# A change to a kernel

A Trainium2 kernel in raw Bass for eight cores. Each change is traced through the code before it is run; then its result is given, and at the end why.

## The inputs

From the reference program:

~~~python
kernel_name = 'mk_prb_d1_jaxref_1024_b3e958'
def setup_inputs(seed: int = 0):
    np.random.seed(seed)
    _w = jnp.asarray
    def _L0_attn_setup():
        import jax, jax.numpy as jnp
        import numpy as np
        EMBED_DIM = 1024
        NUM_HEADS = 16
        HEAD_DIM = EMBED_DIM // NUM_HEADS
        key = jax.random.key(seed)
        k1, k2, k3 = jax.random.split(key, 3)
        B, S, E = (2, 2048, EMBED_DIM)
        x = jax.random.normal(k1, (B, S, E), dtype=jnp.float32)
        w_qkv = jax.random.normal(k2, (3 * E, E), dtype=jnp.float32) * (1.0 / np.sqrt(E))
        w_out = jax.random.normal(k3, (E, E), dtype=jnp.float32) * (1.0 / np.sqrt(E))
        return {'x': x, 'w_qkv': w_qkv, 'w_out': w_out}
    _L0_attn_in = _L0_attn_setup()
    def _L0_ffn_setup():
        import jax, jax.numpy as jnp
        import numpy as np
        B, S, D, H, E, K = (4, 2048, 1024, 4096, 4, 2)
        key = jax.random.key(seed)
        ks = jax.random.split(key, 7)
        s1 = 1.0 / np.sqrt(D)
        s2 = 1.0 / np.sqrt(H)
        return {'x': jax.random.normal(ks[0], (B, S, D), jnp.float32), 'w1': jax.random.uniform(ks[1], (E, D, H), jnp.float32, -s1, s1), 'b1': jax.random.uniform(ks[2], (E, H), jnp.float32, -s1, s1), 'w2': jax.random.uniform(ks[3], (E, H, D), jnp.float32, -s2, s2), 'b2': jax.random.uniform(ks[4], (E, D), jnp.float32, -s2, s2), 'wr': jax.random.uniform(ks[5], (D, E), jnp.float32, -s1, s1), 'br': jax.random.uniform(ks[6], (E,), jnp.float32, -s1, s1)}
    _L0_ffn_in = _L0_ffn_setup()
    _d = {
        "L0_attn_x": _L0_attn_in["x"],
        "L0_attn_w_qkv": _L0_attn_in["w_qkv"],
        "L0_attn_w_out": _L0_attn_in["w_out"],
        "L0_ffn_w1": _L0_ffn_in["w1"],
        "L0_ffn_b1": _L0_ffn_in["b1"],
        "L0_ffn_w2": _L0_ffn_in["w2"],
        "L0_ffn_b2": _L0_ffn_in["b2"],
        "L0_ffn_wr": _L0_ffn_in["wr"],
        "L0_ffn_br": _L0_ffn_in["br"],
    }
    _x0 = _d["L0_attn_x"]
    _d["L0_attn_x"] = jax.random.normal(jax.random.fold_in(jax.random.key(seed), 1), (8, 2048, 1024), dtype=_x0.dtype)
    del _x0
    return _d
~~~

## The kernel

This version passes the check below. Parts that the changes do not touch are left out, as marked.

~~~python
import contextlib
import numpy as np
import concourse.bass as bass
import concourse.mybir as mybir
from concourse.bass_utils import run_bass_kernel_spmd
F32 = mybir.dt.float32
BF16 = mybir.dt.bfloat16
I32 = mybir.dt.int32
AF = mybir.ActivationFunctionType
ALU = mybir.AluOpType
AX = mybir.AxisListType
S = 2048
D = 1024
NE = 4
HID = 4096
NTS = 16
NDC = 8
NPAIR = 8
CAP = 1152
ENGINES = ("sync", "gpsimd", "tensor", "vector", "scalar")
class _Plan:
    def __init__(self):
        self.blocks = [{e: [] for e in ENGINES}]
        self.conds = {}
    def brk(self, cond=None):
        self.blocks.append({e: [] for e in ENGINES})
        if cond is not None:
            self.conds[len(self.blocks) - 1] = cond
    def emit(self, eng, fn):
        self.blocks[-1][eng].append(fn)
    def run(self, nc):
# ... lines 32 to 35 left out
            def body(e, ops):
                if cond is None:
                    for f in ops:
                        f(e)
                else:
                    with e.If(cond(e)):
                        for f in ops:
                            f(e)
# ... lines 44 to 49 left out
def build_nc():
    nc = bass.Bass("TRN2", target_bir_lowering=False)
    x_h = nc.dram_tensor("x", [S, D], F32, kind="ExternalInput")
    wqk_h = nc.dram_tensor("wqk", [NPAIR, 128, 2048], F32, kind="ExternalInput")
    wv_h = nc.dram_tensor("wv", [2, 128, 4096], F32, kind="ExternalInput")
    wo_h = nc.dram_tensor("wo", [128, 8192], F32, kind="ExternalInput")
    w1_h = nc.dram_tensor("w1", [NE, D, HID], F32, kind="ExternalInput")
    b1_h = nc.dram_tensor("b1", [NE, HID], F32, kind="ExternalInput")
    w2_h = nc.dram_tensor("w2", [NE, HID, D], F32, kind="ExternalInput")
    b2_h = nc.dram_tensor("b2", [NE, D], F32, kind="ExternalInput")
    wr_h = nc.dram_tensor("wrt", [NE, D], F32, kind="ExternalInput")
    br_h = nc.dram_tensor("br", [NE], F32, kind="ExternalInput")
    y_h = nc.dram_tensor("y", [S, D], F32, kind="ExternalOutput")
    xn_h = nc.dram_tensor("xn_tm", [S, D], BF16, kind="Internal")
    base = (nc.sbuf_base + 31) // 32 * 32
    def at(name, shape, dt, off):
        return nc.alloc_sbuf_tensor_at(name, shape, dt, offset=base + off)
    top = [0]
    def small(name, shape, dt=F32):
        size = 2 if dt == BF16 else 4
        for s in shape[1:]:
            size *= s
        t = at(name, shape, dt, top[0])
        top[0] += (size + 31) // 32 * 32
        return t
# ... lines 75 to 85 left out
    c0125 = small("c0125", [128, 1])
    cneg1 = small("cneg1", [128, 1])
    cm05 = small("cm05", [128, 1])
    br_bc = small("br_bc", [128, 4])
# ... lines 90 to 125 left out
    g2b = small("g2b", [128, 64], BF16)
    g3b = small("g3b", [128, 64], BF16)
    idx_sb = small("idx_sb", [128, 64], I32)
    gate_sb = small("gate_sb", [128, 64])
    SMALL = 14080
    assert top[0] <= SMALL, top[0]
    o_xn, o_v, o_g, o_qk = SMALL, SMALL + 32768, SMALL + 65536, SMALL + 81920
    o_p = o_qk + 16384
    o_cat = o_p + 24576
    o_wv = o_cat + 32768
    o_wp = o_wv + 16384
    o_xg = o_wp + 8192
    xn_fm = at("xn_fm", [128, NDC * S], BF16, o_xn)
    v_sb = at("v_sb", [128, NTS * NPAIR * 192], BF16, o_v)
    q_sb = [at(f"q{i}", [128, S], BF16, o_qk + 8192 * i) for i in range(2)]
    k_sb = [at(f"k{i}", [128, S], BF16, o_qk + 4096 + 8192 * i) for i in range(2)]
    p_sb = [at(f"p{i}", [128, 1024], BF16, o_p + 2048 * i) for i in range(3)]
    rcp = at("rcp", [128, 512], F32, o_p + 6144)
    coefT = at("coefT", [128, S], BF16, o_p + 20480)
    cat = at("cat", [128, NPAIR * S], BF16, o_cat)
    wv = [at(f"wv{i}", [128, 4096], BF16, o_wv + 8192 * i) for i in range(2)]
    wo = at("wo_sb", [128, 8192], BF16, o_wv)
    wp = [at(f"wp{i}", [128, 2048], BF16, o_wp + 4096 * i) for i in range(2)]
    wr_bc = at("wr_bc", [128, 4096], F32, o_xg)
    junk = at("junk", [128, 1024], BF16, o_xg + 16384)
    ohB = at("ohB", [128, 64 * 80], BF16, o_xg)
    ohA = [at(f"ohA{i}", [128, 2048], BF16, o_xg + 10240 + 4096 * i) for i in range(2)]
    xt_off = [o_wv + 8192 + 4096 * t for t in range(2)] + [o_p + 4096 * t for t in range(6)] + \
        [o_cat + 4096 * t for t in range(8)]
    xt = [at(f"xt{t}", [128, 2048], F32, xt_off[t]) if t % 2 == 0 else None for t in range(NTS)]
    xr = [at(f"xr{i}", [128, 1024], F32, o) for i, o in
          enumerate((o_wp, o_wp + 4096, o_p + 16384))]
    w1b = [at(f"w1b{i}", [128, 4096], BF16, o_xn + 8192 * i) for i in range(4)]
    h_sb = at("h_sb", [128, 16 * CAP], BF16, o_v)
    gacc = at("gacc", [128, 1024], F32, o_v + 36864)
    c8 = at("c8", [8, 1024], F32, o_p + 16384)
    cst = at("cst", [128, 1024], BF16, o_wp + 6144)
    dst4 = [at(f"dst{i}", [128, 1024], F32, o_cat + 36864 + 4096 * i) for i in range(4)]
    gw = at("gw", [128, 4096], BF16, o_v + 40960)
    w2b = [at(f"w2b{i}", [128, 4096], BF16, o_qk + 8192 * i) for i in range(4)]
    yacc = at("yacc", [128, 9 * 1024], F32, o_cat)
    xg = at("xg", [128, 8 * CAP], BF16, o_xg)
    xstA = [at(f"xstA{i}", [128, 1024], BF16, o_p + 8192 + 2048 * i) for i in range(4)]
    xstB = [at(f"xstB{i}", [128, 1024], BF16, o_cat + 36864 + 2048 * i) for i in range(9)]
    assert o_xg + 18432 <= nc.sbuf_top - base, (o_xg + 18432, nc.sbuf_top - base)
    def xtile(ts):
        return xt[ts - ts % 2][:, (ts % 2) * 1024:(ts % 2 + 1) * 1024]
    P01 = nc.alloc_psum_tensor("P01", [128, 1024], F32)
    P23 = nc.alloc_psum_tensor("P23", [128, 1024], F32)
    P45 = nc.alloc_psum_tensor("P45", [128, 1024], F32)
    P67 = nc.alloc_psum_tensor("P67", [128, 1024], F32)
    SB = [P01, P23]
    FB = [P67[:, 0:512], P67[:, 512:1024]]
    ctx = contextlib.ExitStack()
    names = ["SX", "SWR", "SWO", "SXN", "SB2", "ST", "SV", "SS", "SG", "SXT", "SGW"]
    for pre, n in (("SXD", 8), ("SWV", 2), ("SWQ", 2), ("SXR", 3), ("SY", 3), ("SA", 2),
                   ("SGA", 9), ("SWA", 4), ("SWB", 4), ("SCD", 4)):
        names += [f"{pre}{i}" for i in range(n)]
    sem = {n: ctx.enter_context(nc.semaphore(n)) for n in names}
    C = {n: 0 for n in sem}
    P = _Plan()
    def W(eng, s, v):
        if v > 0:
            P.emit(eng, lambda e, s=s, v=v: e.wait_ge(sem[s], v))
    def I(eng, s, fn, n=1):
        if n >= 16 and C[s] > 0:
            W(eng, s, C[s])
        C[s] += n
        v = C[s]
        P.emit(eng, lambda e, fn=fn, s=s, n=n: fn(e).then_inc(sem[s], n))
        return v
    def E(eng, fn):
        P.emit(eng, fn)
    def VD(fn):
        E("vector", fn)
        E("vector", lambda v: v.drain())
    for j in range(8):
        I("sync", f"SXD{j}", lambda e, j=j: e.dma_start(
            xt[2 * j][:].rearrange("p (t d) -> p t d", d=1024),
            x_h.ap()[j * 256:(j + 1) * 256, :].rearrange("(t p) d -> p t d", p=128)), 16)
        if j == 0:
            v_b1 = I("sync", "SX", lambda e: e.dma_start(
                b1st[:].rearrange("r (k c) -> r k c", k=4),
                b1_h.ap().rearrange("k (r c) -> r k c", r=32)), 16)
            v_wr = I("sync", "SX", lambda e: e.dma_start(
                wr_bc[0:1, :], wr_h.ap().rearrange("(a k) d -> a (k d)", a=1)), 16)
            v_br = I("sync", "SWR", lambda e: e.dma_start(
                br_bc[:], bass.AP(br_h, 0, [[0, 128], [1, 4]])), 16)
    v_wq = {}
    def load_wqk(hp):
        v_wq[hp] = I("gpsimd", f"SWQ{hp % 2}", lambda g: g.dma_start(wp[hp % 2][:], wqk_h.ap()[hp]), 16)
    def load_wv(i):
        I("gpsimd", f"SWV{i}", lambda g: g.dma_start(wv[i][:], wv_h.ap()[i]), 16)
    def _consts1(g):
        g.memset(ident[:], 1.0)
# ... lines 221 to 223 left out
        g.memset(cm05[:], -0.5)
        g.memset(cneg1[:], -1.0)
        g.memset(cneg8[:], -8.0)
        g.memset(c0125[:], 0.125)
# ... lines 228 to 281 left out
    guard = [("SS", v_wb[6]), ("SS", v_wb[7])]
# ... lines 283 to 291 left out
    def group(key, pre, mms, evict):
# ... lines 293 to 306 left out
        return gen()
    def qk_group(hp, tt, isq, eng="vector"):
        w = wp[hp % 2]
        dst = (q_sb if isq else k_sb)[hp % 2]
        o = 0 if isq else 128
        def pre():
            return [(f"SWQ{hp % 2}", v_wq[hp])] + [xn_ev[ts] for ts in range(tt * 4, tt * 4 + 4)]
# ... lines 314 to 317 left out
        def evict(bank, v):
            W("vector", "ST", v)
            e = I("vector", "SV", lambda d: d.tensor_copy(dst[:, tt * 512:(tt + 1) * 512], bank))
            (q_ev if isq else k_ev)[(hp, tt)] = ("SV", e)
            return ("SV", e)
        return group(("q" if isq else "k", hp, tt), pre, mms, evict)
    def v_group(half, ts, on_act):
        def pre():
            return [(f"SWV{half}", 16), xn_ev[ts]]
# ... lines 327 to 330 left out
        def evict(bank, v):
            dst = bass.AP(v_sb, (ts * NPAIR + half * 4) * 192,
                          [[NTS * NPAIR * 192, 128], [192, 4], [128, 2], [1, 64]])
            src = bank.rearrange("p (g h c) -> p g h c", g=4, h=2)
            if on_act:
                W("scalar", "ST", v)
                r = ("SS", I("scalar", "SS", lambda s: s.activation(dst, src, AF.Identity)))
            else:
                W("vector", "ST", v)
                r = ("SV", I("vector", "SV", lambda d: d.tensor_copy(dst, src)))
            v_ev[(half, ts)] = r
            return r
        return group(("v", half, ts), pre, mms, evict)
    def run_all(g):
        for _ in g:
            pass
    def logit(ts, k, half):
        if (ts, k, half) == (0, 0, 0):
            W("vector", "SS", v_wb[7])
            W("vector", "SWR", C["SWR"])
            W("vector", "SG", v_c2)
        if half == 0:
            E("vector", lambda v: v.drain())
        E("vector", lambda v: v.scalar_tensor_tensor(
            junk[:, half * 512:(half + 1) * 512], xtile(ts)[:, half * 512:(half + 1) * 512], mv[:, 2 * ts:2 * ts + 1],
            wr_bc[:, k * 1024 + half * 512:k * 1024 + (half + 1) * 512],
            ALU.subtract, ALU.mult,
            accum_out=lraw[:, half * 64 + ts * 4 + k:half * 64 + ts * 4 + k + 1]))
    xnb = [at(f"xnb{i}", [128, 1024], BF16, o_qk + 8192 + 2048 * i) for i in range(4)]
    def norm_stats(j):
        W("vector", f"SXD{j}", 16)
        for ts in (2 * j, 2 * j + 1):
# ... lines 363 to 368 left out
        for ts in (2 * j, 2 * j + 1):
# ... lines 370 to 372 left out
        sl = slice(2 * j, 2 * j + 2)
        E("vector", lambda v: v.drain())
        v_ng = I("vector", "SV", lambda v: v.tensor_scalar_mul(nmr_a[:, sl], mv3[:, sl, 0], -1.0))
        W("scalar", "SV", v_mv)
        E("scalar", lambda s: s.activation(std_a[:, sl], mv3[:, sl, 1], AF.Ln, bias=ceps[:, 0:1]))
        E("scalar", lambda s: s.drain())
        v_r = I("scalar", "SS", lambda s: s.activation(
            r_a[:, sl], std_a[:, sl], AF.Exp, scale=cm05[:, 0:1]))
        W("gpsimd", "SS", v_r)
        W("gpsimd", "SV", v_ng)
        return I("gpsimd", "SG", lambda g: g.tensor_tensor(
            nmr_a[:, sl], nmr_a[:, sl], r_a[:, sl], ALU.mult))
    def norm_rows(ts, v_nm):
        W("scalar", "SG", v_nm)
        if ts >= 4:
            W("scalar", "ST", v_tr[ts - 4])
            W("scalar", "SXN", 16 * (ts - 3))
        v_xn[ts] = I("scalar", "SS", lambda s: s.activation(
            xnb[ts % 4][:], xtile(ts), AF.Identity, bias=nmr_a[:, ts:ts + 1], scale=r_a[:, ts:ts + 1]))
        W("sync", "SS", v_xn[ts])
        if ts >= 1:
            W("sync", "SXN", C["SXN"])
        C["SXN"] += 16
        E("sync", lambda e: e.dma_start(
            xn_h.ap()[ts * 128:(ts + 1) * 128, :], xnb[ts % 4][:]).then_inc(sem["SXN"], 16))
    def transpose_in(ts):
        tb = SB[ts % 2]
        W("tensor", "SS", v_xn[ts])
        W("tensor", *trg[ts % 2])
        for dc in range(NDC):
            fn = (lambda t, dc=dc: t.matmul(
                tb[:, dc * 128:(dc + 1) * 128], xnb[ts % 4][:, dc * 128:(dc + 1) * 128],
                identb[:], start=True, stop=True))
            if dc < NDC - 1:
                E("tensor", fn)
            else:
                v_tr[ts] = I("tensor", "ST", fn)
    def transpose_out(ts):
        eng = "vector" if ts % 2 == 0 else "scalar"
        W(eng, "ST", v_tr[ts])
        dst = bass.AP(xn_fm, ts * 128, [[NDC * S, 128], [S, NDC], [1, 128]])
        src = SB[ts % 2][:].rearrange("p (c t) -> p c t", t=128)
        if ts % 2 == 0:
            xn_ev[ts] = ("SV", I("vector", "SV", lambda v: v.tensor_copy(dst, src)))
        else:
            xn_ev[ts] = ("SS", I("scalar", "SS", lambda s: s.activation(dst, src, AF.Identity)))
        trg[ts % 2] = xn_ev[ts]
    first_logits = [(ts, k, half) for ts in (0, 1, 2, 3, 8) for k in range(NE) for half in range(2)]
    for j in range(10):
# ... lines 422 to 433 left out
                run_all(v_group(0, ts, True))
            if j % 2 == 1:
                run_all(qk_group(0, (j - 3) // 2, False))
                run_all(qk_group(0, (j - 3) // 2, True))
        if j < 8:
            transpose_in(2 * j)
            transpose_in(2 * j + 1)
        for _ in range((0, 0, 4, 5, 5, 5, 5, 5, 5, 6)[j]):
            logit(*first_logits.pop(0))
        if j == 5:
            E("vector", lambda v: v.drain())
            v_t01 = I("vector", "SV", lambda v: v.memset(cnt[:, 0:1], 0.0))
            W("gpsimd", "SV", v_t01)
            load_wv(1)
    steps = [(hp, qt, kb) for hp in range(NPAIR) for qt in range(4) for kb in range(4 * qt + 4)]
    n_st = len(steps)
    v_qk, v_exp, v_msk, v_av = {}, {}, {}, {}
    v_mult = {}
    last_mult = [("SV", C["SV"])]
    W("scalar", "SV", C["SV"])
    W("scalar", "SG", v_c2)
    W("tensor", "SG", v_c2)
    W("vector", "SG", v_c2)
    W("vector", "SXN", C["SXN"])
    def geom(i):
        hp, qt, kb = steps[i]
        jd = max(kb - 4 * qt, 0)
        return hp, qt, kb, 128 * jd, 512 - 128 * jd
    def need(key):
        while key not in done:
            fill(1)
    def emit_qk(i):
        hp, qt, kb, qo, n = geom(i)
        need(("k", hp, kb // 4))
        need(("q", hp, qt))
        sb = SB[i % 2]
        if i >= 2:
            W("tensor", "SS", v_exp[i - 2])
        else:
            W("tensor", *trg[i % 2])
        if kb % 4 == 0:
            W("tensor", *k_ev[(hp, kb // 4)])
        if kb == 0:
            W("tensor", *q_ev[(hp, qt)])
        for h in range(2):
            fn = (lambda t, h=h: t.matmul(
                sb[:, h * 512:h * 512 + n],
                k_sb[hp % 2][h * 64:h * 64 + 64, kb * 128:(kb + 1) * 128],
                q_sb[hp % 2][h * 64:h * 64 + 64, qt * 512 + qo:(qt + 1) * 512],
                start=True, stop=True))
            if h == 0:
                E("tensor", fn)
            else:
                v_qk[i] = I("tensor", "ST", fn)
    def emit_exp(i):
        hp, qt, kb, qo, n = geom(i)
        W("scalar", "ST", v_qk[i])
        if i >= 3:
            W("scalar", "ST", v_av[i - 3])
        src = SB[i % 2][:].rearrange("p (h c) -> p h c", h=2)[:, :, 0:n]
        dst = p_sb[i % 3][:].rearrange("p (h c) -> p h c", h=2)[:, :, 0:n]
        v_exp[i] = I("scalar", "SS", lambda s: s.activation(
            dst, src, AF.Exp, bias=cneg8[:, 0:1], scale=c0125[:, 0:1]))
        if kb >= 4 * qt:
            W("vector", "SS", v_exp[i])
            d = p_sb[i % 3][:].rearrange("p (h c) -> p h c", h=2)[:, :, 0:128]
            m = bass.AP(tri_bf, 0, [[128, 128], [0, 2], [1, 128]])
            v_msk[i] = I("vector", "SV", lambda v: v.tensor_tensor(d, d, m, ALU.mult))
    def emit_av(i):
        hp, qt, kb, qo, n = geom(i)
        if i in v_msk:
            W("tensor", "SV", v_msk[i])
        else:
            W("tensor", "SS", v_exp[i])
        half = hp // 4
        need(("v", half, kb))
        W("tensor", *v_ev[(half, kb)])
        if kb == 0:
            W("tensor", *last_mult[0])
        st, sp = kb == 0, kb == 4 * qt + 3
        p = p_sb[i % 3]
        o = (kb * NPAIR + hp) * 192
        for h in range(2):
            fn = (lambda t, h=h: t.matmul(
                P45[:, h * 512 + qo:(h + 1) * 512], v_sb[:, o + h * 64:o + h * 64 + 128],
                p[:, h * 512:h * 512 + n], start=st, stop=sp))
            if h == 0:
                E("tensor", fn)
            else:
                v_av[i] = I("tensor", "ST", fn)
        if sp:
            W("scalar", "ST", v_av[i])
            W("scalar", *last_mult[0])
            E("scalar", lambda s: s.activation(rcp[0:64, :], P45[64:128, 0:512], AF.Ln))
            v_ln = I("scalar", "SS", lambda s: s.activation(rcp[64:128, :], P45[0:64, 512:1024], AF.Ln))
            W("scalar", "SS", v_ln)
            v_rx = I("scalar", "SS", lambda s: s.activation(rcp[:], rcp[:], AF.Exp, scale=cneg1[:, 0:1]))
            W("vector", "SS", v_rx)
            if dveq:
                E("vector", lambda v: v.drain())
            v_m = 0
            for h in range(2):
                r = slice(h * 64, h * 64 + 64)
                v_m = I("vector", "SV", lambda v, r=r, h=h: v.tensor_tensor(
                    cat[r, hp * S + qt * 512:hp * S + (qt + 1) * 512],
                    P45[r, h * 512:(h + 1) * 512], rcp[r, :], ALU.mult))
            v_mult[(hp, qt)] = v_m
            last_mult[0] = ("SV", v_m)
    fq = []
    popped = [0]
    def fill(n):
        while n > 0 and fq:
            try:
                next(fq[0])
                popped[0] += 1
                n -= 1
            except StopIteration:
                fq.pop(0)
        assert n <= 0 or not fq
    dveq = []
    for ts in (9, 10, 11, 12, 13, 14, 15, 4, 5, 6, 7):
        for k in range(NE):
            for half in range(2):
                dveq.append(lambda ts=ts, k=k, half=half: logit(ts, k, half))
    lgt3 = lgt[:].rearrange("p (t k) -> p t k", k=4)
    rt = {}
    def r_logits():
        E("vector", lambda v: v.drain())
        VD(lambda v: v.tensor_tensor(lgt[:], lraw[:, 0:64], lraw[:, 64:128], ALU.add))
        VD(lambda v: v.tensor_tensor(lgt3, lgt3, bass.AP(r_a, 0, [[16, 128], [1, 16], [0, 4]]), ALU.mult))
        VD(lambda v: v.tensor_tensor(lgt3, lgt3, bass.AP(br_bc, 0, [[4, 128], [0, 16], [1, 4]]), ALU.add))
    def r_max():
        VD(lambda v: v.tensor_reduce(m1a[:], lgt3, AX.X, ALU.max))
        v_d = I("vector", "SV", lambda v: v.tensor_tensor(
            g2a[:].rearrange("p (t k) -> p t k", k=4), lgt3,
            bass.AP(m1a, 0, [[16, 128], [1, 16], [0, 4]]), ALU.subtract))
        W("scalar", "SV", v_d)
        rt["ex"] = I("scalar", "SS", lambda s: s.activation(exa[:], g2a[:], AF.Exp))
    l_e = bass.AP(lgt, 0, [[64, 128], [4, 16], [1, 4], [0, 4]])
    l_j = bass.AP(lgt, 0, [[64, 128], [4, 16], [0, 4], [1, 4]])
    cmpa4 = cmpa[:].rearrange("p (t e j) -> p t e j", e=4, j=4)
    cmpb4 = cmpb[:].rearrange("p (t e j) -> p t e j", e=4, j=4)
    def r_cmp():
        E("vector", lambda v: v.tensor_tensor(cmpa4, l_j, l_e, ALU.is_gt))
        VD(lambda v: v.tensor_tensor(cmpb4, l_j, l_e, ALU.is_equal))
        VD(lambda v: v.tensor_tensor(cmpb4, cmpb4, bass.AP(lowt, 0, [[16, 128], [0, 16], [4, 4], [1, 4]]),
                                     ALU.mult))
        VD(lambda v: v.tensor_tensor(cmpa[:], cmpa[:], cmpb[:], ALU.add))
    def r_mask():
        VD(lambda v: v.tensor_reduce(cnt[:], cmpa[:].rearrange("p (q j) -> p q j", j=4), AX.X, ALU.add))
        VD(lambda v: v.tensor_single_scalar(mask2[:], cnt[:], 1.5, ALU.is_le))
    def r_gate():
        W("vector", "SS", rt["ex"])
        VD(lambda v: v.tensor_tensor(g2a[:], exa[:], mask2[:], ALU.mult))
        VD(lambda v: v.tensor_reduce(Sa[:], g2a[:].rearrange("p (t k) -> p t k", k=4), AX.X, ALU.add))
        VD(lambda v: v.reciprocal(rSa[:], Sa[:]))
    def r_gate2():
        VD(lambda v: v.tensor_tensor(
            agate[:].rearrange("p (t k) -> p t k", k=4), g2a[:].rearrange("p (t k) -> p t k", k=4),
            bass.AP(rSa, 0, [[16, 128], [1, 16], [0, 4]]), ALU.mult))
        coef3 = coef[:].rearrange("p (t k) -> p t k", k=8)
        E("vector", lambda v: v.memset(coef3[:, :, 4:8], 1.0))
        E("vector", lambda v: v.memset(coefT[:], 0.0))
        rt["coef"] = I("vector", "SV", lambda v: v.tensor_scalar(
            coef3[:, :, 0:4], agate[:].rearrange("p (t k) -> p t k", k=4), -1.0, 1.0, ALU.mult, ALU.add))
        fq.insert(1 if fq else 0, rank_group())
    def rank_group():
        def gen():
            bank_i[0] += bank_i[0] % 2
            bank_i[0] += 2
            W("tensor", *guard[0])
            W("tensor", *guard[1])
            W("tensor", "SV", rt["coef"])
            E("tensor", lambda t: t.matmul(FB[0][:, 0:64], tri[:], mask2[:], start=True, stop=True))
# ... lines 608 to 610 left out
            v_e = I("vector", "SV", lambda v: v.tensor_copy(totf[:], FB[1][:, 0:64]))
            guard[0] = guard[1] = ("SV", v_e)
            dveq[0:0] = [r_cum, r_slot, r_pos, r_hot, r_split] + [(lambda c=c: r_val(c)) for c in range(5)] + \
                [(lambda e_=e_, k=k: r_low(e_, k)) for e_ in range(NE) for k in range(4)]
            yield
        return gen()
    def r_cum():
        E("vector", lambda v: v.drain())
        E("vector", lambda v: v.tensor_copy(tid_f[:], tid_i[:]))
        VD(lambda v: v.tensor_copy(cumA[:], totf[:]))
        bufs = [cumA, cumB]
        for lev in range(4):
            d = 4 << lev
            src, dst = bufs[lev % 2], bufs[(lev + 1) % 2]
            E("vector", lambda v, src=src, dst=dst, d=d: v.tensor_copy(dst[:, 0:d], src[:, 0:d]))
            VD(lambda v, src=src, dst=dst, d=d: v.tensor_tensor(
                dst[:, d:64], src[:, d:64], src[:, 0:64 - d], ALU.add))
# ... lines 628 to 642 left out
    def r_pos():
        VD(lambda v: v.tensor_copy(posi[:], posf[:]))
        VD(lambda v: v.tensor_single_scalar(posi[:], posi[:], 7, ALU.arith_shift_right))
        VD(lambda v: v.tensor_copy(hib[:], posi[:]))
        VD(lambda v: v.scalar_tensor_tensor(lob[:], hib[:], -128.0, posf[:], ALU.mult, ALU.add))
        for tt in range(4):
            fq.insert(1 if fq else 0, coef_group(tt))
    def r_hot():
        W("vector", "SG", v_c2)
        VD(lambda v: v.tensor_tensor(
            hot[:].rearrange("p (q t) -> p q t", t=16), bass.AP(hib, 0, [[64, 128], [1, 64], [0, 16]]),
            bass.AP(iotb, 0, [[128, 128], [0, 64], [1, 16]]), ALU.is_equal))
    def r_split():
        VD(lambda v: v.tensor_copy(g1b[:], agate[:]))
        VD(lambda v: v.tensor_tensor(cumA[:], agate[:], g1b[:], ALU.subtract))
        VD(lambda v: v.tensor_copy(g2b[:], cumA[:]))
        VD(lambda v: v.tensor_tensor(cumB[:], cumA[:], g2b[:], ALU.subtract))
        VD(lambda v: v.tensor_copy(g3b[:], cumB[:]))
    def r_val(c):
        dst = bass.AP(ohB, c * 16, [[5120, 128], [80, 64], [1, 16]])
        src = hot[:].rearrange("p (q t) -> p q t", t=16)
        if c == 0:
            E("vector", lambda v: v.tensor_scalar(dst, src, tid_f[:, 0:1], None, ALU.mult))
        elif c == 1:
            E("vector", lambda v: v.tensor_tensor(
                bass.AP(ohB, c * 16, [[5120, 128], [320, 16], [80, 4], [1, 16]]),
                hot[:].rearrange("p (s e t) -> p s e t", e=4, t=16),
                bass.AP(iotb, 0, [[128, 128], [1, 16], [0, 4], [0, 16]]), ALU.mult))
        else:
            g = (g1b, g2b, g3b)[c - 2]
            E("vector", lambda v: v.tensor_tensor(
                dst, src, bass.AP(g, 0, [[64, 128], [1, 64], [0, 16]]), ALU.mult))
    v_oh = {}
    def r_low(e_, k):
        if k == 0:
            E("vector", lambda v: v.drain())
            if e_ >= 2:
                need(("oh", e_ - 2))
                W("vector", "ST", v_oh[e_ - 2])
        rt[("low", e_)] = I("vector", "SV", lambda v: v.tensor_tensor(
            ohA[e_ % 2][:, k * 512:(k + 1) * 512].rearrange("p (s m) -> p s m", m=128),
            bass.AP(iotb, 0, [[128, 128], [0, 4], [1, 128]]),
            bass.AP(lob, k * 16 + e_, [[64, 128], [4, 4], [0, 128]]), ALU.is_equal))
        if k == 3:
            fq.insert(1 if fq else 0, oh_group(e_))
    def oh_group(e_):
        def pre():
            return [("SV", rt[("low", e_)])]
# ... lines 691 to 694 left out
        def evict(bank, v):
            v_oh[e_] = v
            W("vector", "ST", v)
            E("vector", lambda d: d.drain())
            VD(lambda d: d.tensor_copy(cmpa[:, 0:80], bank[:, 0:80]))
            E("vector", lambda d: d.scalar_tensor_tensor(
                cmpa[:, 80:96], cmpa[:, 16:32], 128.0, cmpa[:, 0:16], ALU.mult, ALU.add))
            VD(lambda d: d.tensor_tensor(cmpa[:, 96:112], cmpa[:, 32:48], cmpa[:, 48:64], ALU.add))
            E("vector", lambda d: d.tensor_copy(idx_sb[:, e_ * 16:(e_ + 1) * 16], cmpa[:, 80:96]))
            rt["idx"] = I("vector", "SV", lambda d: d.tensor_tensor(
                gate_sb[:, e_ * 16:(e_ + 1) * 16], cmpa[:, 96:112], cmpa[:, 64:80], ALU.add))
            return ("SV", rt["idx"])
        return group(("oh", e_), pre, mms, evict)
    def coef_group(tt):
        def gen():
            b = bank_i[0] % 2
            bank_i[0] += 1
            W("tensor", *guard[b])
            W("tensor", "SV", rt["coef"])
            v_t = 0
# ... lines 715 to 723 left out
            v_e = I("vector", "SV", lambda v: v.tensor_copy(coefT[32:40, sl], coefT[0:8, sl]))
            guard[b] = ("SV", v_e)
            rt["coefT"] = v_e
            yield
        return gen()
    for f in (r_logits, r_max, r_cmp, r_mask, r_gate, r_gate2):
        dveq.append(f)
    v_xr, v_yst, v_oe = {}, {}, {}
    def load_xr(ts):
        b = ts % 3
        if ts >= 3:
            W("sync", f"SY{b}", v_yst[ts - 3])
        v_xr[ts] = I("sync", f"SXR{b}", lambda e: e.dma_start(
            xr[b][:], x_h.ap()[ts * 128:(ts + 1) * 128, :]), 16)
    def store_y(ts, e):
        W("sync", "SV", e)
        v_yst[ts] = I("sync", f"SY{ts % 3}", lambda s: s.dma_start(
            y_h.ap()[ts * 128:(ts + 1) * 128, :], xr[ts % 3][:]), 16)
        if ts + 3 < NTS:
            load_xr(ts + 3)
    def o_group(ts, half):
        def pre():
            return [("SWO", 16), ("SV", v_mult[(NPAIR - 1, ts // 4)])]
        mms = [lambda t, bank, ec=ec: t.matmul(
            bank, cat[:, ec * S + ts * 128:ec * S + (ts + 1) * 128],
            wo[:, ec * 1024 + half * 512:ec * 1024 + (half + 1) * 512],
            start=(ec == 0), stop=(ec == NDC - 1)) for ec in range(NDC)]
        def evict(bank, v):
            if half == 0:
                W("vector", f"SXR{ts % 3}", v_xr[ts])
            W("vector", "ST", v)
            e = I("vector", "SV", lambda d: d.tensor_tensor(
                xr[ts % 3][:, half * 512:(half + 1) * 512], bank,
                xr[ts % 3][:, half * 512:(half + 1) * 512], ALU.add))
            if half == 1:
                store_y(ts, e)
            return ("SV", e)
        return group(("o", ts, half), pre, mms, evict)
    w1v, w2v, xgv = {}, {}, {}
    def emit_w1(step, b):
        e_, u = divmod(step, 2)
        w1v[(step, b)] = I("gpsimd", f"SWA{b}", lambda g: g.dma_start(
            w1b[b][:].rearrange("p (dc hh) -> p dc hh", hh=512),
            w1_h.ap()[e_, :, u * 2048 + b * 512:u * 2048 + (b + 1) * 512]
            .rearrange("(dc p) hh -> p dc hh", p=128)), 16)
    def emit_w2(step, b):
        e_, u = divmod(step, 2)
        r0 = u * 2048 + b * 512
        w2v[(step, b)] = I("gpsimd", f"SWB{b}", lambda g: g.dma_start(
            w2b[b][:].rearrange("p (hc d2) -> p hc d2", d2=1024),
            w2_h.ap()[e_, r0:r0 + 512, :].rearrange("(hc p) d2 -> p hc d2", p=128)), 16)
    def gather(q, t, buf, free=0):
        W("gpsimd", "SXT", free)
        return I("gpsimd", f"SGA{t}", lambda g: g.indirect_dma_start(
            buf[:], None, xn_h.ap(), bass.IndirectOffsetOnAxis(idx_sb[:, q:q + 1], 0)), 16)
    def transpose_rows(t, buf, v_ga):
        W("sync", f"SGA{t}", v_ga)
        C["SXT"] += 16
        E("sync", lambda s: s.dma_start_transpose(
            bass.AP(xg, t * 128, [[8 * CAP, 128], [CAP, 8], [1, 128]]), buf[:]).then_inc(sem["SXT"], 16))
    pair_fill = {hp: [] for hp in range(NPAIR)}
    for hp in range(NPAIR - 1):
        a = []
        for tt in range(4):
            a += [qk_group(hp + 1, tt, False), qk_group(hp + 1, tt, True)]
        if hp < 4:
            vs = [v_group(1, ts, False) for ts in range(4 * hp, 4 * hp + 4)]
            a = [x for pr in zip(a[0::2], a[1::2], vs) for x in pr]
        pair_fill[hp] = [(x, 8) for x in a]
    def cost(i):
        hp, qt, kb, qo, n = geom(i)
        return 0.14 + 2 * n * 0.00095 + (2.0 if kb == 0 else 0.0)
    emit_qk(0)
    emit_qk(1)
    emit_exp(0)
    dacc = 0.0
    first_rows = list(range(9))
    o_early = [[0, 1], [2, 3], [4]]
    for i in range(n_st):
        hp, qt, kb = steps[i]
        if qt == 0 and kb == 0:
            while fq and hp > 0:
                fill(1)
            fq.extend(g for g, _ in pair_fill[hp])
            tot = sum(u for _, u in pair_fill[hp])
            cum, csum_ = 0.0, sum(cost(k) for k in range(i, i + 40))
            popped[0] = 0
            if hp < NPAIR - 2:
                W("gpsimd", "ST", C["ST"])
                load_wqk(hp + 2)
            if hp == 4:
                W("gpsimd", "ST", C["ST"])
                I("gpsimd", "SWO", lambda g: g.dma_start(wo[:], wo_h.ap()), 16)
            if hp == NPAIR - 1:
                W("gpsimd", "ST", C["ST"])
        if i + 2 < n_st:
            emit_qk(i + 2)
        if i + 1 < n_st:
            emit_exp(i + 1)
        cum += cost(i)
        if hp < NPAIR - 1:
            fill(max(0, int(round(tot * min(1.0, cum / (0.92 * csum_)))) - popped[0]))
        else:
            fill(3 if kb else 10)
        dacc += 1.25
        while dacc >= 1.0:
            dacc -= 1.0
            if dveq:
                dveq.pop(0)()
        emit_av(i)
        last = kb == 4 * qt + 3
        if hp == 4 and qt == 3 and kb == 8:
            assert not dveq and ("oh", NE - 1) in done
            W("gpsimd", "SV", rt["idx"])
            W("gpsimd", "SXN", C["SXN"])
        if hp == 5 and kb == 0 and qt != 1 and first_rows:
            W("gpsimd", "SXT", C["SXT"])
            W("gpsimd", "ST", v_av[i])
            for t in first_rows[:4]:
                transpose_rows(t, xstA[t % 4], gather(t, t, xstA[t % 4]))
            del first_rows[:4]
        if hp == NPAIR - 1 and last:
            if qt == 0:
                W("sync", "ST", C["ST"])
                W("sync", "SV", C["SV"])
                for ts in range(3):
                    load_xr(ts)
                emit_w1(0, 0)
                emit_w1(0, 1)
            if qt < 3:
                fq.extend(o_group(ts, half) for ts in o_early[qt] for half in range(2))
    xgv[0] = C["SXT"]
    while fq:
        fill(1)
    o_late = [ts for ts in range(NTS) if ts > o_early[2][-1]]
    W("gpsimd", "ST", C["ST"])
    W("gpsimd", *last_mult[0])
    emit_w1(0, 2)
    emit_w1(0, 3)
    for g_ in guard + last_mult:
        W("tensor", *g_)
    PH = [P45[:, 0:512], P45[:, 512:1024], P67[:, 0:512], P67[:, 512:1024]]
    PY = [P01, P23]
    def ffn(slot0, ntiles, first):
        n = 3 if ntiles % 3 == 0 else 2
        N = ntiles * 128 // n
        state = {"h": 0, "y": 0, "c": 0, "gw": 0, "ts": 0}
        geluv, evict, hblk, ylast = {}, {}, {}, {}
        def tile_q(e_, t):
            return e_ * 16 + slot0 // 128 + t
        def gathers(e_):
            return {t: gather(tile_q(e_, t), t, xstB[t], C["SXT"]) for t in range(ntiles)}
        def transposes(e_, v_ga):
            for t in range(ntiles):
                transpose_rows(t, xstB[t], v_ga[t])
            xgv[e_] = C["SXT"]
        def scatter(e_, t, v_st):
            W("gpsimd", "SV", v_st)
            if t == 0 and e_ > 0:
                W("gpsimd", "SA0", C["SA0"])
                W("gpsimd", "SA1", C["SA1"])
            if t == 0 and e_ == 3:
                for k in range(4):
                    W("gpsimd", f"SCD{k}", C[f"SCD{k}"])
            q = tile_q(e_, t)
            I("gpsimd", "SA%d" % (t % 2), lambda g: g.indirect_dma_start(
                y_h.ap(), bass.IndirectOffsetOnAxis(idx_sb[:, q:q + 1], 0),
                yacc[:, t * 1024:(t + 1) * 1024], None, compute_op=ALU.add), 16)
        def emit_h(step):
# ... lines 893 to 895 left out
            for hc in range(16):
# ... lines 897 to 899 left out
                for k in range(n):
                    i = state["h"]
                    bank = PH[i % 4]
                    if i >= 4:
                        W("tensor", "SS", geluv[i - 4])
                    v_g = 0
                    for dc in range(NDC):
# ... lines 907 to 911 left out
                        if dc == NDC - 1:
                            v_g = I("tensor", "ST", fn)
                        else:
                            E("tensor", fn)
                    W("scalar", "ST", v_g)
                    col = e_ * 32 + u * 16 + hc
                    geluv[i] = I("scalar", "SS", lambda s, hc=hc, k=k, bank=bank, col=col: s.activation(
                        h_sb[:, hc * CAP + k * N:hc * CAP + (k + 1) * N],
                        bank[:, 0:N], AF.Gelu, bias=b1_sb[:, col:col + 1]))
                    state["h"] += 1
                if hc % 4 == 3:
                    hblk[(step, b)] = v_g
                if first and step == 6 and hc % 2 and state["ts"] < NTS:
                    dense()
                if first and step == 0 and o_late:
                    o_tile(o_late.pop(0))
                if first and step == 0 and hc % 4 == 1:
                    W("gpsimd", "ST", v_g)
                    emit_w2(0, hc // 4)
        def py_next():
            i = state["y"]
            if i >= 2:
                W("tensor", "SV", evict[i - 2])
            state["y"] += 1
            return i, PY[i % 2]
        def g_rows(mms, add=False):
            i, pt = py_next()
            v_g = 0
            for half in range(2):
                for k, (grp, col, rhs, o, st, sp) in enumerate(mms):
                    fn = (lambda t, grp=grp, col=col, rhs=rhs, o=o, st=st, sp=sp, half=half: t.matmul(
                        pt[32 * grp:32 * grp + 32, half * 512:(half + 1) * 512],
                        bass.AP(hfake, col, [[128, 128], [0, 32]]),
                        rhs[:, o + half * 512:o + (half + 1) * 512], start=st, stop=sp))
                    if half == 1 and k == len(mms) - 1:
                        v_g = I("tensor", "ST", fn)
                    else:
                        E("tensor", fn)
            W("vector", "ST", v_g)
            if add:
                E("vector", lambda v: v.drain())
                evict[i] = I("vector", "SV", lambda v: v.tensor_tensor(gacc[:], pt[:], gacc[:], ALU.add))
            else:
                evict[i] = I("vector", "SV", lambda v: v.tensor_copy(gacc[:], pt[:]))
            return v_g
        def g_sum(e_, v_gacc):
            i, pt = py_next()
            W("tensor", "SV", v_gacc)
            v_g = 0
            for half in range(2):
                v_g = I("tensor", "ST", lambda t, half=half: t.matmul(
                    pt[0:8, half * 512:(half + 1) * 512], sel[:, e_ * 8:e_ * 8 + 8],
                    gacc[:, half * 512:(half + 1) * 512], start=True, stop=True))
            W("vector", "ST", v_g)
            if not state["c"]:
                W("vector", "SB2", 16)
            state["c"] = 1
            E("vector", lambda v: v.drain())
            evict[i] = I("vector", "SV", lambda v: v.tensor_tensor(c8[:], pt[0:8, :], c8[:], ALU.add))
        def o_tile(ts):
            i, pt = py_next()
            v_o = 0
            for ec in range(NDC):
                for half in range(2):
                    fn = (lambda t, ec=ec, half=half: t.matmul(
                        pt[:, half * 512:(half + 1) * 512],
                        cat[:, ec * S + ts * 128:ec * S + (ts + 1) * 128],
                        wo[:, ec * 1024 + half * 512:ec * 1024 + (half + 1) * 512],
                        start=(ec == 0), stop=(ec == NDC - 1)))
                    if ec == NDC - 1 and half == 1:
                        v_o = I("tensor", "ST", fn)
                    else:
                        E("tensor", fn)
            W("vector", f"SXR{ts % 3}", v_xr[ts])
            W("vector", "ST", v_o)
            evict[i] = I("vector", "SV", lambda v: v.tensor_tensor(
                xr[ts % 3][:], pt[:], xr[ts % 3][:], ALU.add))
            store_y(ts, evict[i])
        def c_init():
            for b in range(3):
                W("vector", f"SY{b}", C[f"SY{b}"])
            E("vector", lambda v: v.memset(cst[:], 0.0))
            v_c8 = I("vector", "SV", lambda v: v.memset(c8[:], 0.0))
            W("sync", "SV", v_c8)
            I("sync", "SB2", lambda e: e.dma_start(c8[4:8, :], b2_h.ap()), 16)
            for b in range(3):
                W("gpsimd", f"SY{b}", C[f"SY{b}"])
        def load_gw(c):
            W("gpsimd", "ST", state["gw"])
            state["gwv"] = I("gpsimd", "SGW", lambda g: g.dma_start(
                gw[:].rearrange("p (hc d) -> p hc d", d=1024),
                w2_h.ap()[NE - 1, c * 512:(c + 1) * 512, :]
                .rearrange("(hc p) d -> p hc d", p=128)), 16)
        def c_final():
            E("vector", lambda v: v.drain())
            VD(lambda v: v.tensor_copy(cst[0:8, :], c8[:]))
            E("vector", lambda v: v.tensor_tensor(cst[32:40, :], c8[:], cst[0:8, :], ALU.subtract))
            state["cst"] = I("vector", "SV", lambda v: v.tensor_copy(cst[64:72, :], cst[0:8, :]))
            W("vector", "SXT", C["SXT"])
        def dense():
# ... lines 1012 to 1027 left out
            I("gpsimd", f"SCD{ts % 4}", lambda g: g.dma_start(
                y_h.ap()[ts * 128:(ts + 1) * 128, :], dst4[ts % 4][:], accum_op=ALU.add), 16)
        def emit_y(step):
            e_, u = divmod(step, 2)
            v_ga = 0
            if first and step == 0:
                c_init()
            for t in range(ntiles):
                if first and step < 6 and t == 1:
                    g_rows([(b, e_ * 32 + u * 16 + 4 * b + j, w2b[b], j * 1024, j == 0, j == 3)
                            for j in range(4) for b in range(4)])
                    v_ga = C["SV"]
                if first and step < 4 and t in (4, 8):
                    W("tensor", "SGW", state["gwv"])
                    state["gw"] = g_rows([(j, 3 * 32 + (2 * step + t // 8) * 4 + j, gw, j * 1024, True, True)
                                          for j in range(4)], add=(t == 8))
                    v_ga = C["SV"]
                if first and step < 6 and t == 2:
                    g_sum(e_, v_ga)
                if first and step < 4 and t in (0, 4):
                    load_gw(2 * step + t // 4)
                if first and step == 6 and state["ts"] < NTS:
                    dense()
                i, pt = py_next()
# ... lines 1052 to 1116 left out
_CACHE = {}
# ... lines 1118 to 1131 left out
    wo = np.ascontiguousarray(
        wout.reshape(1024, 8, 128).transpose(2, 1, 0).reshape(128, 8192))
# ... lines 1134 to 1144 left out
~~~

## The check

Each version is built for the chip and then run in the instruction-level simulator with its race detector on. The run must end, and the outputs must be finite and agree with the reference within bounds. A version can fail by a data race, a semaphore race, a deadlock, NaN or inf, wrong values, a read of memory that it has not written, or a refusal by the build. The simulator fills memory that was never written with NaN and refuses most reads of bytes that still belong to an earlier tile.

## Change 1, to the kernel above

~~~diff
--- before.py
+++ after.py
@@ -141,6 +141,7 @@
     k_sb = [at(f"k{i}", [128, S], BF16, o_qk + 4096 + 8192 * i) for i in range(2)]
     p_sb = [at(f"p{i}", [128, 1024], BF16, o_p + 2048 * i) for i in range(3)]
     rcp = at("rcp", [128, 512], F32, o_p + 6144)
+    usb = [at(f"usb{i}", [128, 1024], F32, o) for i, o in enumerate((o_wv, o_p + 16384, o_qk))]
     coefT = at("coefT", [128, S], BF16, o_p + 20480)
     cat = at("cat", [128, NPAIR * S], BF16, o_cat)
     wv = [at(f"wv{i}", [128, 4096], BF16, o_wv + 8192 * i) for i in range(2)]
@@ -449,7 +450,9 @@
     n_st = len(steps)
     v_qk, v_exp, v_msk, v_av = {}, {}, {}, {}
     v_mult = {}
-    last_mult = [("SV", C["SV"])]
+    last_u = [("SV", C["SV"])] * 2
+    u_read = [("SG", C["SG"])]
+    pend, later = [], []
     W("scalar", "SV", C["SV"])
     W("scalar", "SG", v_c2)
     W("tensor", "SG", v_c2)
@@ -508,8 +511,6 @@
         half = hp // 4
         need(("v", half, kb))
         W("tensor", *v_ev[(half, kb)])
-        if kb == 0:
-            W("tensor", *last_mult[0])
         st, sp = kb == 0, kb == 4 * qt + 3
         p = p_sb[i % 3]
         o = (kb * NPAIR + hp) * 192
@@ -517,28 +518,38 @@
             fn = (lambda t, h=h: t.matmul(
                 P45[:, h * 512 + qo:(h + 1) * 512], v_sb[:, o + h * 64:o + h * 64 + 128],
                 p[:, h * 512:h * 512 + n], start=st, stop=sp))
+            if kb == 0:
+                W("tensor", *last_u[h])
             if h == 0:
                 E("tensor", fn)
             else:
                 v_av[i] = I("tensor", "ST", fn)
         if sp:
-            W("scalar", "ST", v_av[i])
-            W("scalar", *last_mult[0])
-            E("scalar", lambda s: s.activation(rcp[0:64, :], P45[64:128, 0:512], AF.Ln))
-            v_ln = I("scalar", "SS", lambda s: s.activation(rcp[64:128, :], P45[0:64, 512:1024], AF.Ln))
-            W("scalar", "SS", v_ln)
-            v_rx = I("scalar", "SS", lambda s: s.activation(rcp[:], rcp[:], AF.Exp, scale=cneg1[:, 0:1]))
-            W("vector", "SS", v_rx)
-            if dveq:
-                E("vector", lambda v: v.drain())
-            v_m = 0
+            u = usb[0 if hp < 4 else 1 if hp < NPAIR - 1 else 2]
+            W("vector", "ST", v_av[i])
+            W("vector", *u_read[0])
+            for h in range(2):
+                last_u[h] = ("SV", I("vector", "SV", lambda v, h=h: v.tensor_copy(
+                    u[:, h * 512:(h + 1) * 512], P45[:, h * 512:(h + 1) * 512])))
+            pend.append(lambda: normalise(hp, qt, u, last_u[1]))
+    def normalise(hp, qt, u, copied):
+        W("scalar", *copied)
+        W("scalar", *u_read[0])
+        E("scalar", lambda s: s.activation(rcp[0:64, :], u[64:128, 0:512], AF.Ln))
+        v_ln = I("scalar", "SS", lambda s: s.activation(rcp[64:128, :], u[0:64, 512:1024], AF.Ln))
+        W("scalar", "SS", v_ln)
+        v_rx = I("scalar", "SS", lambda s: s.activation(rcp[:], rcp[:], AF.Exp, scale=cneg1[:, 0:1]))
+        eng, s = ("gpsimd", "SG") if hp < 3 else ("vector", "SV")
+        def times():
+            W(eng, "SS", v_rx)
+            W(eng, *copied)
             for h in range(2):
                 r = slice(h * 64, h * 64 + 64)
-                v_m = I("vector", "SV", lambda v, r=r, h=h: v.tensor_tensor(
+                v_mult[(hp, qt)] = (s, I(eng, s, lambda e, r=r, h=h: e.tensor_tensor(
                     cat[r, hp * S + qt * 512:hp * S + (qt + 1) * 512],
-                    P45[r, h * 512:(h + 1) * 512], rcp[r, :], ALU.mult))
-            v_mult[(hp, qt)] = v_m
-            last_mult[0] = ("SV", v_m)
+                    u[r, h * 512:(h + 1) * 512], rcp[r, :], ALU.mult)))
+            u_read[0] = v_mult[(hp, qt)]
+        later.append(times)
     fq = []
     popped = [0]
     def fill(n):
@@ -743,7 +754,7 @@
             load_xr(ts + 3)
     def o_group(ts, half):
         def pre():
-            return [("SWO", 16), ("SV", v_mult[(NPAIR - 1, ts // 4)])]
+            return [("SWO", 16), v_mult[(NPAIR - 1, ts // 4)]]
         mms = [lambda t, bank, ec=ec: t.matmul(
             bank, cat[:, ec * S + ts * 128:ec * S + (ts + 1) * 128],
             wo[:, ec * 1024 + half * 512:ec * 1024 + (half + 1) * 512],
@@ -774,6 +785,7 @@
             w2_h.ap()[e_, r0:r0 + 512, :].rearrange("(hc p) d2 -> p hc d2", p=128)), 16)
     def gather(q, t, buf, free=0):
         W("gpsimd", "SXT", free)
+        W("gpsimd", *u_read[0])
         return I("gpsimd", f"SGA{t}", lambda g: g.indirect_dma_start(
             buf[:], None, xn_h.ap(), bass.IndirectOffsetOnAxis(idx_sb[:, q:q + 1], 0)), 16)
     def transpose_rows(t, buf, v_ga):
@@ -811,20 +823,25 @@
             if hp < NPAIR - 2:
                 W("gpsimd", "ST", C["ST"])
                 load_wqk(hp + 2)
-            if hp == 4:
-                W("gpsimd", "ST", C["ST"])
-                I("gpsimd", "SWO", lambda g: g.dma_start(wo[:], wo_h.ap()), 16)
-            if hp == NPAIR - 1:
-                W("gpsimd", "ST", C["ST"])
+        if hp == 4 and qt == 0 and kb == 3:
+            W("gpsimd", "ST", C["ST"])
+            W("gpsimd", *u_read[0])
+            I("gpsimd", "SWO", lambda g: g.dma_start(wo[:], wo_h.ap()), 16)
         if i + 2 < n_st:
             emit_qk(i + 2)
         if i + 1 < n_st:
             emit_exp(i + 1)
+        while later:
+            later.pop(0)()
+        while pend:
+            pend.pop(0)()
         cum += cost(i)
         if hp < NPAIR - 1:
             fill(max(0, int(round(tot * min(1.0, cum / (0.92 * csum_)))) - popped[0]))
         else:
             fill(3 if kb else 10)
+        if hp == NPAIR - 1 and qt and kb == 3:
+            fq.extend(o_group(ts, half) for ts in o_early[qt - 1] for half in range(2))
         dacc += 1.25
         while dacc >= 1.0:
             dacc -= 1.0
@@ -846,21 +863,22 @@
             if qt == 0:
                 W("sync", "ST", C["ST"])
                 W("sync", "SV", C["SV"])
+                W("sync", *v_mult[(NPAIR - 2, 3)])
                 for ts in range(3):
                     load_xr(ts)
                 emit_w1(0, 0)
                 emit_w1(0, 1)
-            if qt < 3:
-                fq.extend(o_group(ts, half) for ts in o_early[qt] for half in range(2))
     xgv[0] = C["SXT"]
+    pend.pop(0)()
+    later.pop(0)()
     while fq:
         fill(1)
     o_late = [ts for ts in range(NTS) if ts > o_early[2][-1]]
     W("gpsimd", "ST", C["ST"])
-    W("gpsimd", *last_mult[0])
+    W("gpsimd", *last_u[1])
     emit_w1(0, 2)
     emit_w1(0, 3)
-    for g_ in guard + last_mult:
+    for g_ in guard + last_u:
         W("tensor", *g_)
     PH = [P45[:, 0:512], P45[:, 512:1024], P67[:, 0:512], P67[:, 512:1024]]
     PY = [P01, P23]
@@ -927,6 +945,7 @@
                     o_tile(o_late.pop(0))
                 if first and step == 0 and hc % 4 == 1:
                     W("gpsimd", "ST", v_g)
+                    W("gpsimd", *u_read[0])
                     emit_w2(0, hc // 4)
         def py_next():
             i = state["y"]
@@ -970,6 +989,7 @@
             evict[i] = I("vector", "SV", lambda v: v.tensor_tensor(c8[:], pt[0:8, :], c8[:], ALU.add))
         def o_tile(ts):
             i, pt = py_next()
+            W("tensor", *v_mult[(NPAIR - 1, ts // 4)])
             v_o = 0
             for ec in range(NDC):
                 for half in range(2):
~~~

### Trace

**Step 1. The hunks in order.**
- `usb`: three [128, 1024] F32 views (4096 B each) at `o_wv`, `o_p + 16384`, `o_qk`.
- `last_mult` becomes `last_u` (one entry per P45 bank), `u_read`, and the lists `pend`, `later`.
- `emit_av`: the kb == 0 wait becomes one per bank. At group end VectorE copies P45 to `u`.
- `normalise`/`times`: Ln reads `u`, Exp reads `rcp`. The multiply into `cat` runs on GpSimd (SG) for hp < 3, else VectorE (SV).
- `o_group`: `v_mult` now holds a (semaphore, value) pair.
- `gather`: extra wait on `u_read[0]`.
- Main loop: the `wo` load moves to hp 4, qt 0, kb 3. The hp 7 line `W("gpsimd", "ST", C["ST"])` is deleted. `later` and `pend` are drained, and the early `o_group` extension moves to kb 3.
- hp 7, qt 0 end: a sync wait on `v_mult[(NPAIR - 2, 3)]`.
- After the loop: the last `pend`/`later`, then waits on `last_u`.
- `emit_w2` and `o_tile`: extra waits.

**Step 2. Addresses.** `o_xn` = 14080, `o_v` = 46848, `o_qk` = 96000, `o_p` = 112384, `o_cat` = 136960, `o_wv` = 169728, `o_wp` = 186112, `o_xg` = 194304. `usb0` is 169728..173824, inside `wv0`. `usb1` is 128768..132864, up to `coefT` at 132864. `usb2` is 96000..100096, exactly `q_sb[0]`. No allocation grows.

**Step 3. Does `usb0` hit live `wv0` bytes?** The first copy follows `W("vector", "ST", v_av[i])` at i = 3. The `v_group(0, ...)` matmuls come earlier in the prologue, and `pair_fill` holds only `v_group(1, ...)`. Matmuls complete in program order, so the ST wait covers them. Closed.

**Step 4. Does `usb1` hit `xtile(6)` or `xr[2]`?** `xtile(6)` has the same 4096 bytes. Its logits are among the first 88 `dveq` items. At 1.25 per step these end near step 71, while hp 4 starts at step 160, with many drains between. `xr[2]` is loaded at the end of hp 7, qt 0, behind `W("sync", *v_mult[(NPAIR - 2, 3)])`. That multiply was emitted at hp 7, kb 1, and itself waits on `v_rx`, so the ScalarE reads are covered too. Closed.

**Step 5. `usb2` against `q_sb[0]` and `w2b[0]`.** hp 7 uses `q_sb[1]`. The hp 6 matmuls precede the hp 7 `v_av` value that the copy waits on. `w2b[0]` is overwritten in `emit_w2`, now behind `W("gpsimd", *u_read[0])`, which names (7, 3). The same wait protects `rcp` under `w2b[2]`.

**Step 6. Queue timing of `pend` and `later`.** Group (0, 0) ends at i = 3 and appends to `pend`. At i = 4 `later` is empty and `pend` runs `normalise`. At i = 5 `times` runs. The next copy is at i = 11, so `u_read[0]` then names (0, 0). In a middle trip, (3, 3) ends at i = 159, `normalise` runs at 160, and `times` at 161. The `wo` load at hp 4, kb 3 is i = 163, so its `W("gpsimd", *u_read[0])` names (3, 3), the last reader of `usb0`. The last group is handled by `pend.pop(0)()` and `later.pop(0)()`. `last_u[1]`, evaluated late, is still the same group's copy.

**Step 7. P45.** The copy reads all 128 partitions and both banks. The AV matmuls write 128 rows (64 value columns plus 64 neighbours), and kb == 0 covers all 512 columns, so nothing unwritten is read. At the next kb == 0, bank h waits on `last_u[h]`: bank 4 may be rewritten while bank 5 is still copied, and those are different banks. No two engines share a bank here.

**Step 8. `rcp` and operand rules.** Ln writes `rcp` after `W("scalar", *u_read[0])`, the previous multiply. Exp waits on `v_ln`. The new GpSimd `tensor_tensor` reads `u` and `rcp`, both SBUF, and writes `cat` in SBUF, never PSUM. For h = 1 both inputs start at partition 64; for h = 0 at partition 0. Legal.

**Step 9. The removed drain.** The GpSimd writes for hp 0, 1, 2 land on the bytes of `xtile(8)`, `xtile(9)`, `xtile(10)`. The logits of ts 8 end in the prologue, and `logit(9, 0, 0)` begins with a drain before the copy at i = 3. Then `W(eng, *copied)` orders GpSimd after that copy. ts 9 and ts 10 are the first 16 `dveq` items, over before hp 1 starts at i = 40. Closed by `W(eng, *copied)`.

**Step 10. `o_group` over all of `cat`.** It waits on (7, ts // 4) under SV. hp 3 to 6 precede it on VectorE. hp 0 to 2 were on SG, and VectorE waited on each through `W("vector", *u_read[0])`. At hp 7, qt 1, kb 3, (7, 0) already exists; at qt 3, (7, 1) does. `o_tile` gets its own wait. Closed.

**Step 11. What did the deleted hp 7 wait protect?** GpSimd's next instructions after it were `emit_w1(0, 0)` and `emit_w1(0, 1)` at the end of hp 7, qt 0. `w1b[0]` is `o_xn`..`o_xn + 8192` and `w1b[1]` the next 8192 B: the first four `dc` rows of `xn_fm`. `qk_group` waits on `xn_ev`, the events of the writes to `xn_fm`; its matmul lines are left out, but its operands are the projection weights and the normalised input those events guard. `pair_fill[6]` holds `qk_group(7, tt, ...)`, so TensorE needs `xn_fm` until the end of hp 6.

**Step 12. Does anything else hold GpSimd back?** Its stream from hp 5 on, in order:
- hp 5 start (i = 200): `W("gpsimd", "ST", C["ST"])`, `load_wqk(7)`.
- hp 5, qt 0, 2, 3 at kb 0: waits on `v_av[i]` (at qt 2 and 3 on SXT too), then gathers, which also wait on `u_read[0]`. The last is at i = 224, t = 8.
- hp 6 (i = 240..279): nothing. `load_wqk` needs hp < 6, `first_rows` is empty, and `times` runs on VectorE.
- hp 7, qt 0 end: `emit_w1(0, 0)`, whose `I` adds a wait only if `C["SWA0"] > 0`, and it is 0. Likewise SWA1.

The new and old waits beside it, `W("sync", "ST", ...)`, `W("sync", "SV", ...)` and `W("sync", *v_mult[...])`, sit on the sync engine, while the two loads are issued by GpSimd. Engines have separate instruction streams joined only by semaphores, by the Trainium skill's architecture page. The latest TensorE value GpSimd has seen is `v_av[224]`, in hp 5. The rest of the hp 5 fill and the whole hp 6 fill are unordered with these DMA writes.

**Step 13. Could another chain order it?** The gather's `u_read[0]` at i = 224 is at most a multiply emitted before that step. SXT and SGA values also date from hp 5 or earlier. None reaches a TensorE read of hp 6. The later `W("gpsimd", "ST", C["ST"])` after the loop guards only `emit_w1(0, 2)` and `emit_w1(0, 3)`. The finding stands.

**Step 14. Deadlock.** Each added wait names a value already emitted, so no cycle arises. SG is raised only by GpSimd, SV only by VectorE.

**Step 15. Weighing.** Moving the `wo` load also dropped the hp 7 ST wait on GpSimd. With it gone, the w1 loads overwrite `xn_fm` while qk matmuls of hp 5 and 6 may still read it, and GpSimd idles through hp 6, so it would run far ahead. Wrong projections would follow, but the race detector meets the unordered write first. The forecast is a data race on `xn_fm`/`w1b[0]`, `w1b[1]`.

Verdict before the run: it fails with a data race (chance of passing: 4 in 100).

### Result

The version failed with a data race.

~~~text
RaceCondition: Single-core race (core 0)
WRITE(w1b0_134) without proper synchronization with prior op READ(xn_fm_98) which is PE instruction #1817, but this WRITE is only synchronized with PE instructions through #1813. The current op is SDMA packets on SWDGE queue 0 (qPoolDynamic) engines 0,1,2,3,4,5,6,7,8,9,10,11,12,13,14,15 (#20 on engine 0).
Prior Instruction I-4195 :  PE Matmult out=[dt.float32@P67_set:[[1024, 128], [1, 512]]] in=[dt.bfloat16@xn_fm_98_set+1536:[[16384, 128], [1, 512]], dt.bfloat16@wp0_116_set+128:[[2048, 128], [1, 128]]] start_tensor_calc=True stop_tensor_calc=False tile_size=(128, 128) tile_position=(0, 0) 
Current Instruction I-561 :  PL DMACopy out=[dt.bfloat16@w1b0_134_set:[[4096, 128], [512, 8], [1, 512]]] in=[dt.float32@w1_set:[[4096, 128], [524288, 8], [1, 512]]] queue=qPoolDynamic mode=Copy oob_is_err=True cce_op=AluOpType.bypass single_packet=False ant_dge_precooked=False  update:S[SWA0]+=16
~~~

## Trying a fix

Steps 11 to 13 found it: the `w1b0` write is `emit_w1(0, 0)`, PE #1817 is a matmul reading `xn_fm` and `wp0`, and GpSimd's TensorE waits reach only #1813. The deleted hp 7 ST wait must return, after the `fq` drain and before both w1 loads.

~~~diff
--- before.py
+++ after.py
@@ -824,4 +824,6 @@
                 W("gpsimd", "ST", C["ST"])
                 load_wqk(hp + 2)
+            if hp == NPAIR - 1:
+                W("gpsimd", "ST", C["ST"])
         if hp == 4 and qt == 0 and kb == 3:
             W("gpsimd", "ST", C["ST"])
~~~

At hp 7 the queue `fq` has been drained, so `C["ST"]` covers every matmul of `qk_group(7, tt, ...)`, the last readers of `xn_fm`, and both w1 loads follow the wait. The count is already emitted, and TensorE needs nothing from GpSimd after it, so no cycle arises. The remaining risk is a later race around `usb`, `rcp` or `cat` that the first message hid; the printed waits appear to cover those. Chance of passing: 88 in 100.

The patched version passed the check.

The run confirms that the restored wait removes the reported race and that no second fault follows in the check; the patched version was not run on a chip. The hunk cures the fault and keeps all of the `usb` change. It gives up only GpSimd running ahead into hp 7. The forecast's "TensorE needs nothing from GpSimd after it" is false: it later waits on "SGW". No cycle arises because TensorE reaches the awaited count without those loads.

## Why change 1 failed

The deciding rule is that engines run independently and only semaphores order them; it stands in the Trainium skill's architecture page, and the kernel's separate streams show it. Before the change, GpSimd's own wait at the start of hp 7, after `while fq and hp > 0`, protected these bytes. A chip would be harmed too (not run): nothing holds GpSimd during hp 6, so weights can replace `xn_fm` before later projections read it.

The trace in hindsight. The forecast of the failure was right, and by the true cause. Step 12 decided it by listing GpSimd's stream up to "The latest TensorE value GpSimd has seen is `v_av[224]`". Recounted, hp 5 starts at 200, and its qt 3, kb 0 is 224. The message confirms a `xn_fm` read that this value does not cover.

Steps 11 to 13 hold. Step 11 inferred the `xn_fm` operand of `qk_group` from left-out matmul lines, and the message prints that operand. Step 3 also rests on partly left-out prologue and `v_group` lines. The patched version, which adds only this wait, passes, so the checker finds nothing against `usb`, `rcp`, `cat` and P45. The trace named no second fault.

To carry over. When an edit moves a load out of a block and drops the bare wait beside it, list that engine's later writes, by DMA or by compute, and find the last wait that still orders each one after the readers of the buffer it overlays. A wait on another engine's queue counts only if the engine that issues the write also waits for something ordered after that wait.
